# A change to a kernel

A Trainium2 kernel in raw Bass. Each change is traced through the code before it is run; then its result is given, and at the end why.

## The inputs

From the reference program:

~~~python
kernel_name = 'mk_gnn_preln_d4_gnn_r16_2e2a41'
~~~

The reference program's inputs, by name, type and shape:

~~~text
x: float32 [625, 768]
src: int32 [10000]
dst: int32 [10000]
edge_type_3: int32 [10000]
node_type_3: int32 [625]
L0_gnn_W1: float32 [768, 2048]
L0_gnn_a1_src: float32 [4, 512]
L0_gnn_a1_dst: float32 [4, 512]
L0_gnn_b1: float32 [2048]
L0_gnn_W2: float32 [2048, 768]
L0_gnn_a2_src: float32 [1, 768]
L0_gnn_a2_dst: float32 [1, 768]
L0_gnn_b2: float32 [768]
L1_gnn_W1: float32 [768, 2048]
L1_gnn_att_src1: float32 [4, 512]
L1_gnn_att_dst1: float32 [4, 512]
L1_gnn_b1: float32 [2048]
L1_gnn_W2: float32 [2048, 768]
L1_gnn_att_src2: float32 [1, 768]
L1_gnn_att_dst2: float32 [1, 768]
L1_gnn_b2: float32 [768]
L2_gnn_node_emb: float32 [3, 128]
L2_gnn_w_rel1: float32 [3, 896, 896]
L2_gnn_w_root1: float32 [896, 896]
L2_gnn_b1: float32 [896]
L2_gnn_w_rel2: float32 [3, 896, 768]
L2_gnn_w_root2: float32 [896, 768]
L2_gnn_b2: float32 [768]
L2_gnn_w_rel3: float32 [3, 768, 768]
L2_gnn_w_root3: float32 [768, 768]
L2_gnn_b3: float32 [768]
L3_gnn_W1: float32 [768, 768]
L3_gnn_a_src1: float32 [8, 96]
L3_gnn_a_dst1: float32 [8, 96]
L3_gnn_b1: float32 [768]
L3_gnn_W2: float32 [768, 768]
L3_gnn_a_src2: float32 [1, 768]
L3_gnn_a_dst2: float32 [1, 768]
L3_gnn_b2: float32 [768]
~~~

## The kernel

This version passes the check below. Parts that the changes do not touch are left out, as marked.

~~~python
import numpy as np
import concourse.bass as bass
from concourse import mybir
from contextlib import ExitStack
F32, F32R, F16, BF16 = mybir.dt.float32, mybir.dt.float32r, mybir.dt.float16, mybir.dt.bfloat16
U16, I32 = mybir.dt.uint16, mybir.dt.int32
ALU, ACT, AX = mybir.AluOpType, mybir.ActivationFunctionType, mybir.AxisListType
N, D, E, R, TD = 625, 768, 10000, 3, 128
NT = 5
P = N // NT
NP = 628
HC = NP // 2
ET = E // P
EG = 4
NG = ET // EG
BANK = 512
BANKS = 8
STAGED, SPLIT = 3 * 384, 5 * 384
LOADS = 4
WMAX = 384
SLOPE, EPS, ABSENT, FLOOR = 0.2, 1e-5, -1e37, -1e30
PASSES = ((0, 0), (0, 1), (1, 0))
GAT_HEADS = {0: (4, 512), 1: (4, 512), 3: (8, 96)}
RGCN_IN = {1: 7, 2: 7, 3: 6}
RGCN_CHUNKS = {1: ((0, 384), (384, 256), (640, 256)), 2: ((0, 384), (384, 384)), 3: ((0, 384), (384, 384))}
SCRATCH = 512
class Signals:
    def __init__(self, sems, known):
        self.sems, self.known, self.counts, self.seen = sems, known, dict.fromkeys(sems, 0), {}
    def up(self, name, *key, by=1):
        self.counts[name] += by
        self.seen[key] = (name, self.counts[name])
        return self.sems[name], by
    def same(self, key, *other):
        self.seen[other] = self.seen[key]
    def at(self, *key):
        name, value = self.known.get(key, (next(iter(self.sems)), 1))
        return self.sems[name], value
def groups(w):
    return ((0, 4, 256), (4, 1, 256)) if w <= 256 else ((0, 2, BANK), (2, 2, BANK), (4, 1, BANK))
def tick(l, h, t):
    if t == 0:
        yield ("mask_rows", l, h, 0)
    if 0 <= t < NT:
        yield ("score_rows", l, h, t)
    if t + 1 < NT:
        yield ("mask_rows", l, h, t + 1)
    if 1 <= t <= NT:
        yield ("softmax", l, h, t - 1)
    if 3 <= t < NT + 3:
        yield ("attention_T", l, h, t - 3)
def gat_steps(l):
    heads, dh = GAT_HEADS[l]
    if l == 3:
        yield ("project", l, 0, 384)
        yield ("rows", ("project", l, 0, 384))
        yield ("project", l, 1, 384)
        yield ("rows", ("project", l, 1, 384))
        for t in range(heads * NT + 3):
            h, d = t // NT, t % NT
            if t == 0:
                yield from (("scores", l, 0), ("mask_rows", l, 0, 0))
            if h < heads:
                yield ("score_rows", l, h, d)
                if d == NT - 1 and h + 1 < heads:
                    yield ("scores", l, h + 1)
            if t + 1 < heads * NT:
                yield ("mask_rows", l, (t + 1) // NT, (t + 1) % NT)
            if h > 1 and d == 2:
                yield ("elu_sum", l, h - 2, 0)
            if 0 < t <= heads * NT:
                yield ("softmax", l, (t - 1) // NT, (t - 1) % NT)
            if h > 1 and d == 2:
                yield ("elu_high", l, h - 2, 0)
            if t >= 3:
                yield ("attention_T", l, (t - 3) // NT, (t - 3) % NT)
            if h and d == 4:
                yield ("aggregate", l, h - 1, 0)
            if h > 1 and d == 1:
                yield ("elu", l, h - 2, 0)
        h = heads - 1
        yield ("aggregate", l, h, 0)
        yield from (("elu", l, h, 0), ("elu_sum", l, h, 0), ("elu_high", l, h, 0))
    else:
        for h in range(heads + 1):
            new = [("project", l, 2 * h + i, 256) for i in range(2)]
            old = h - 1
            if h < heads:
                yield new[0]
            if h:
                yield ("score_rows", l, old, 4)
                if h > 1:
                    yield ("elu_sum", l, h - 2, 3)
                yield ("softmax", l, old, 3)
                if h > 1:
                    yield ("elu_high", l, h - 2, 3)
            if h < heads:
                yield ("split", new[0], 1)
            if h:
                yield ("softmax", l, old, 4)
            if h < heads:
                yield ("rows", new[0])
            if h:
                for d in range(2, NT):
                    yield ("attention_T", l, old, d)
            if h < heads:
                yield new[1]
                yield ("rows", new[1])
            for f in range(4):
                if h:
                    yield ("aggregate", l, old, f)
                if h < heads:
                    if f == 0:
                        yield from (("scores", l, h), ("mask_rows", l, h, 0))
                    else:
                        yield from (("score_rows", l, h, f), ("mask_rows", l, h, f + 1))
                if h and f:
                    yield ("elu_sum", l, old, f - 1)
                if h < heads and f:
                    yield ("softmax", l, h, f - 1)
                if h and f:
                    yield ("elu_high", l, old, f - 1)
                if h:
                    yield ("elu", l, old, f)
                if h + 1 < heads and f == 1:
                    yield ("split", ("project", l, 2 * h + 2, 256), 0)
                if h < heads and f == 0:
                    yield from (("score_rows", l, h, 0), ("mask_rows", l, h, 1))
            if h < heads:
                yield ("attention_T", l, h, 0)
                yield ("attention_T", l, h, 1)
        yield from (("elu_sum", l, heads - 1, 3), ("elu_high", l, heads - 1, 3))
    h = heads
    for c in range(3):
        yield ("project2", l, c, 256)
        yield ("rows", ("project2", l, c, 256))
    yield ("scores", l, h)
    for t in range(NT + 3):
        yield from tick(l, h, t)
        if t >= 4:
            yield ("output", l, t - 4)
            if t > 4 and l != 3:
                yield ("norm_T", l + 1, t - 5)
    yield ("output", l, NT - 1)
    if l != 3:
        yield ("norm_T", l + 1, NT - 2)
        yield ("norm_T", l + 1, NT - 1)
def rgcn_steps():
    yield ("embed",)
    for i in (1, 2, 3):
        for c, (f0, w) in enumerate(RGCN_CHUNKS[i]):
            for r in range(R):
                yield ("relation", i, c, r, w)
                yield ("rows", ("relation", i, c, r, w))
                if i == 1 and c == 0:
                    for d in range(NT):
                        yield ("mean_T", r, d)
            if i < 3:
                for f in range(w // 128):
                    yield ("combine", i, c, f)
            else:
                yield ("combine_rows", c)
                for d in range(NT):
                    yield ("row_part", c, d)
                    if d and c:
                        yield ("norm_T", 3, d - 1)
    yield ("norm_T", 3, NT - 1)
def steps():
    yield ("bounds",)
    for d in range(NT):
        yield ("count", d)
        yield ("load_x", d)
        if d:
            yield ("norm_T", 0, d - 1)
    yield ("norm_T", 0, NT - 1)
    yield from gat_steps(0)
    yield from gat_steps(1)
    yield from rgcn_steps()
    yield ("graph_again",)
    yield from gat_steps(3)
def weight_tiles(I):
    out = {}
    for l, (heads, dh) in GAT_HEADS.items():
        w1, w2 = I[f"W1_{l}"], I[f"W2_{l}"]
        rows = 128 if l < 3 else 96
        for s in gat_steps(l):
            if s[0] == "project":
                c, w = s[2:]
                out[s] = [(w1[128 * k:128 * k + 128, c * w:c * w + w], 128, w) for k in range(6)]
            if s[0] == "project2":
                c, w = s[2:]
                out[s] = [(w2[rows * k:rows * k + rows, c * w:c * w + w], rows, w)
                          for k in range(heads * dh // rows)]
    for s in rgcn_steps():
        if s[0] == "relation":
            _, i, c, r, w = s
            f0 = RGCN_CHUNKS[i][c][0]
            out[s] = [(I[f"rel_{i}"][r, 128 * k:128 * k + 128, f0:f0 + w], 128, w) for k in range(RGCN_IN[i])]
        if s[0] == "combine":
            _, i, c, f = s
            f0 = RGCN_CHUNKS[i][c][0] + 128 * f
            out[s] = [(I[f"root_{i}"][128 * k:128 * k + 128, f0:f0 + 128], 128, 128) for k in range(RGCN_IN[i])]
        if s[0] == "combine_rows":
            f0, w = RGCN_CHUNKS[3][s[1]]
            out[s] = [(I["root_3"][128 * k:128 * k + 128, f0:f0 + w], 128, w) for k in range(RGCN_IN[3])]
    return out
def build(nc, I, out, known):
    ctx = ExitStack()
    with ctx:
        STEPS = list(steps())
        tiles_of = weight_tiles(I)
        first_tile, W = {}, []
        for s in STEPS:
            first_tile[s] = len(W)
            W += tiles_of.get(s, [])
        wend = {s: first_tile[s] + len(tiles_of.get(s, [])) for s in STEPS}
        def ring(columns):
            wide = next(first_tile[s] for s in STEPS if s[0] == "relation")
            at_col, before = [], []
            for n in range(len(W)):
                size = 256 if n < wide else WMAX
                i = (n if n < wide else n - wide) % (columns // size)
                at_col.append(i * size)
                over = [m for m in range(max(0, n - 16), n)
                        if at_col[m] < i * size + size and i * size < at_col[m] + (256 if m < wide else WMAX)]
                before.append(over[-1] if over else None)
            return at_col, before
        stage_col, stage_before = ring(STAGED)
        pair_col, pair_before = ring(SPLIT)
        def staged(n):
            _, rows, w = W[n]
            return stage[:rows, stage_col[n]:stage_col[n] + w]
        def pair(n, part, w=None):
            _, rows, width = W[n]
            return pairs[:rows, part, pair_col[n]:pair_col[n] + (w or width)]
        def split_limit(s):
            if s[0] == "split":
                used = first_tile[s[1]] + s[2]
            elif s[0] in ("combine", "combine_rows"):
                used = wend[s]
            elif s[0] == "rows":
                used = wend[s[1]]
            else:
                return 0
            return next((n for n in range(used, len(W)) if (pair_before[n] or 0) >= used), len(W))
        names = ["psum_filled", "psum_free_dve", "psum_free_act", "weights_used", "weights_hi", "weights_lo",
                 "hi_ready", "lo_ready", "rows_used", "norm_stats", "norm_rows", "norm_scale", "input_hi",
                 "input_lo", "scores_step", "score_rows", "mask_rows", "relu_rows", "masked", "exp_ready", "prob_step", "prob_ready",
                 "x_bias",
                 "att_hi", "att_lo", "elu_step", "elu_relu", "elu_exp", "x2_hi", "x2_lo", "dve_step",
                 "count_step", "bounds_step", "bounds", "bounds_rows", "count_rows", "edge_sums", "graph", "pool_const", "pool_step", "x_added", "embed", "embed_hi", "mean_step"]
        names += [f"onehot{i}" for i in range(EG)] + [f"onehot_used{i}" for i in range(EG)]
        dmas = ([f"weight_in{i}" for i in range(LOADS)] + [f"x_in{i}" for i in range(2)]
                + [f"x_out{i}" for i in range(2)] + [f"att_vec{i}" for i in range(2)]
                + ["edges_in", "bias_in", "bias2_in", "small_in", "counts_out0", "counts_out1", "counts_in", "graph_out0",
                   "graph_out1", "graph_in"])
        sems = {n: ctx.enter_context(nc.semaphore(n)) for n in names + dmas}
        G = Signals(sems, known)
        up, at = G.up, G.at
        base = -(-nc.sbuf_base // 32) * 32
        def sb(name, shape, dt, off):
            off = -(-off // 32) * 32
            return nc.alloc_sbuf_tensor_at(name, shape, dt, offset=base + off)
        tile_b = 2 * NP * 4
        XB = sb("XB", [128, 7, 2, NP], F32R, 0)
        o1 = 7 * tile_b
        XA = sb("XA", [128, 9, 2, NP], F32R, o1)
        og = o1 + 9 * tile_b
        def sg(name, shape, dt, size):
            nonlocal og
            t = sb(name, shape, dt, og)
            og += -(-size // 32) * 32
            return t
        Hg = sg("Hg", [P, NT, 2, 1024], F32R, NT * 2 * 1024 * 4)
        AT = sg("AT", [P, NT, 2, NP], F32R, NT * 2 * NP * 4)
        oprob = og
        prob = sg("prob", [P, NT, NP], F32, NT * NP * 4)
        Cg = sg("Cg", [P, NT, NP], U16, NT * NP * 2)
        negm = sg("negm", [P, NT, NP], BF16, NT * NP * 2)
        asb = sg("asb", [P, 2, NP], F32, 2 * NP * 4)
        b2b = sg("b2b", [P, D], F32, D * 4)
        ab = sg("ab", [P, 2, 2, WMAX], F32, 4 * WMAX * 4)
        mx = sg("mx", [P, NT], F32, 32)
        den = sg("den", [P, NT], F32, 32)
        rden = sg("rden", [P, NT], F32, 32)
        asp = sg("asp", [P, 2, 8, NT], F32, 2 * 8 * NT * 4)
        asq = sg("asq", [P, 2, NT], F32, 2 * NT * 4)
        ad8 = sg("ad8", [P, 2, NT], F32, 2 * NT * 4)
        asad = sg("asad", [P, 2, 2, NT], F32, 4 * NT * 4)
        junk = sg("junk", [P, 2, WMAX], BF16, 4 * WMAX)
        ol = o1 + 7 * tile_b
        MT = sb("MT", [P, R, NT, 2, NP], F32R, ol); ol += R * NT * 2 * NP * 4
        Hl = sb("Hl", [P, NT, R, 2, WMAX], F32R, ol); ol += NT * R * 2 * WMAX * 4
        cr_in = sb("cr_in", [P, NT, R * N], U16, 0)
        mean = sb("mean", [P, NT, N], F32, NT * R * N * 2)
        b3b = sb("b3b", [P, D], F32, 6 * tile_b)
        oc = o1
        def sc(name, shape, dt, size):
            nonlocal oc
            t = sb(name, shape, dt, oc)
            oc += -(-size // 32) * 32
            return t
        CW = R * N + 1
        iota32 = sc("iota32", [P, CW], I32, CW * 4)
        iota16 = sc("iota16", [P, CW], F16, CW * 2)
        srcs = sc("srcs", [P, EG, CW], F16, EG * CW * 2)
        dsts = sc("dsts", [P, EG, 128], F16, EG * 256)
        zero16 = sc("zero16", [1, BANK], F16, BANK * 2)
        gdst32 = sc("gdst32", [NG, EG * P], I32, EG * P * 4)
        gspan = sc("gspan", [NG, 2], F32, 8)
        gid32 = sc("gid32", [NG, 1], I32, 4)
        gid = sc("gid", [NG, 2], F32, 8)
        first32 = sc("first32", [NG, NT], I32, 4 * NT)
        first = sc("first", [NG, 2, NT], F32, 8 * NT)
        touch = sc("touch", [NG, 3, NT], F32, 12 * NT)
        reach = sc("reach", [1, 2, NT], F32, 8 * NT)
        span = sc("span", [1, 4, NT + 1], F32, 16 * NT + 16)
        bounds = sc("bounds", [1, 2, NT + 1], I32, 8 * NT + 8)
        cr = sc("cr", [P, 2, CW], U16, 2 * CW * 2)
        cn = sc("cn", [P, 2, NP], U16, 2 * NP * 2)
        edge32 = sc("edge32", [P, 3, ET], I32, 3 * ET * 4)
        edgef = sc("edgef", [P, 3, ET], F32, 3 * ET * 4)
        cnt = sc("cnt", [P, NT, R], F32, 60)
        cnt1 = sc("cnt1", [P, NT, R], F32, 60)
        got = sc("got", [P, NT, R], F32, 60)
        oa = -(-max(og, ol) // 32) * 32
        def sa(name, shape, dt, size):
            nonlocal oa
            t = sb(name, shape, dt, oa)
            oa += -(-size // 32) * 32
            return t
        stage = sa("stage", [128, STAGED], F32, STAGED * 4)
        pairs = sa("pairs", [128, 2, SPLIT], F32R, 2 * SPLIT * 4)
        ort = oa
        mn = sa("mn", [128, NP], F32, NP * 4)
        rl = sa("rl", [128, 2, NP], F32, 2 * NP * 4)
        msk = sa("msk", [P, 2, NP], F32, 2 * NP * 4)
        xl = sb("xl", [P, 2, D], F32, ort)
        xo = sb("xo", [P, 2, D], F32, ort + 2 * D * 4)
        assert 4 * D * 4 <= 5 * NP * 4
        hn = sa("hn", [P, D], F32, D * 4)
        ident = sa("ident", [128, 128], F32, 512)
        b1t = sa("b1t", [128, 16], F32, 64)
        bns = sa("bns", [P, 2, 2, 6], F32, 96)
        mv = sa("mv", [P, 2, 2], F32, 16)
        ve = sa("ve", [P, 2, 1], F32, 8)
        rstd = sa("rstd", [P, 2, 1], F32, 8)
        nb = sa("nb", [P, 2, 1], F32, 8)
        mhalf = sa("mhalf", [P, 1], F32, 4)
        inv = sa("inv", [P, NT, R], F32, 60)
        nti = sb("nti", [R, N], I32, oprob)
        ntf = sb("ntf", [R, N], F32, oprob + tile_b)
        nth = sb("nth", [R, NP], F32R, oprob + 2 * tile_b)
        emf = sb("emf", [R, TD], F32, oprob + 3 * tile_b)
        emh = sb("emh", [R, 2, TD], F32R, oprob + 3 * tile_b + 512)
        rid = sb("rid", [R, 1], F32, oprob + 3 * tile_b + 1536)
        rii = sb("rii", [R, 1], I32, oprob + 3 * tile_b + 1568)
        assert base + oa <= nc.sbuf_usable_end, (base + oa, nc.sbuf_usable_end)
        x_scr = nc.dram_tensor("x_scratch", [3, N, D], F32).ap()
        cr_scr = nc.dram_tensor("relation_counts", [N, CW], U16).ap()
        cn_scr = nc.dram_tensor("edge_counts", [N, NP], U16).ap()
        ps = ctx.enter_context(nc.psum_tensor("ps", [128, BANKS * BANK], F32))
        fill_of, place, user = {}, [], {}
        def slot(q):
            s0 = place[q] * BANK
            return ps[:, s0:min(s0 + 2 * BANK, BANKS * BANK)]
        def halves(q, rows, n=HC):
            return slot(q).rearrange("p (c n) -> p c n", c=2)[:rows, :, :n]
        def pitched(q):
            return slot(q)[:P, :NT * 128].rearrange("p (j c) -> p j c", j=NT)[:, :, :P]
        def h2(ap):
            return ap.rearrange("p (c n) -> p c n", c=2)
        def source(s):
            if s[0] == "project":
                return [(XB, k, 128) for k in range(6)]
            if s[0] == "project2":
                if s[1] == 3:
                    return [(XA, k, 96) for k in range(8)]
                return [(XA, k, 128) if k < 9 else (XB, k - 9, 128) for k in range(16)]
            return [((XB if s[1] == 2 else XA), k, 128) for k in range(RGCN_IN[s[1]])]
        def source_ready(s, k):
            if s[0] == "project":
                return ("input lo", s[1], NT - 1)
            if s[0] == "project2":
                return ("x2 lo", s[1], k) if s[1] == 3 else ("x2 lo", s[1], k // 4, k % 4)
            if s[1] == 1:
                return ("embed lo",) if k == 6 else ("input lo", 2, NT - 1)
            c = next(c for c, (f0, w) in enumerate(RGCN_CHUNKS[s[1] - 1]) if f0 <= 128 * k < f0 + w)
            return ("stage lo", s[1] - 1, c, k - RGCN_CHUNKS[s[1] - 1][c][0] // 128)
        def row_dest(s, s0, n, part, w):
            if s[0] == "project":
                c0 = s[2] * w % 1024
                return Hg[:, s0:s0 + n, part, c0:c0 + w]
            if s[0] == "project2":
                return Hg[:, s0:s0 + n, part, s[2] * w:s[2] * w + w]
            return Hl[:, s0:s0 + n, s[3], part, :w]
        def psum_rows(q, n, pitch, w):
            return slot(q)[:P, :n * pitch].rearrange("p (n c) -> p n c", n=n)[:, :, :w]
        def att_of(l, h):
            return XB if l == 3 and h % 2 else AT
        gat_projects = [s for s in STEPS if s[0] in ("project", "project2")]
        loads_x = [s for s in STEPS if s[0] in ("load_x", "output", "combine_rows")]
        def pieces(s):
            if s[0] == "project" and s[1] == 3:
                return [(4 * s[2] + i, 96 * i, 96) for i in range(4)]
            return [(s[2] if s[0] == "project2" else s[2] % 2, 0, s[3])]
        def last_piece(s):
            _, l, h = s
            heads = GAT_HEADS[l][0]
            if h == heads:
                return ("project2", l, 2, 256)
            return ("project", l, 2 * h + 1, 256) if l < 3 else ("project", l, h // 4, 384)
        heads_order = {s[1:]: i for i, s in enumerate(x for x in STEPS if x[0] == "scores")}
        soft_order = {s[1:]: i for i, s in enumerate(x for x in STEPS if x[0] == "softmax")}
        agg_order = {s[1:]: i for i, s in enumerate(x for x in STEPS if x[0] == "aggregate")}
        agg_list = list(agg_order)
        norm_order = {s[1:]: i for i, s in enumerate(x for x in STEPS if x[0] == "norm_T")}
        norm_list = list(norm_order)
        norm_of = {("load_x", d): (0, d) for d in range(NT)}
        norm_of.update({("output", l, d): (l + 1, d) for l in (0, 1) for d in range(NT)})
        norm_of.update({("row_part", 1, d): (3, d) for d in range(NT)})
        xr_keys = ([("load_x", d) for d in range(NT)] + [("output", 0, d) for d in range(NT)]
                   + [("output", 1, d) for d in range(NT)] + [("row_part", c, d) for c in range(2) for d in range(NT)]
                   + [("output", 3, d) for d in range(NT)])
# ... lines 425 to 427 left out
        def agg_key(l, h, f):
            return (l, h, f) if l < 3 else (l, h)
        def x2_place(l, h, f):
            if l == 3:
                return XA, h
            i = 4 * h + f
            return (XA, i) if i < 9 else (XB, i - 9)
        block = ctx.enter_context(nc.Block())
        @block.tensor
        def _(pe):
            mm = nc.tensor.matmul
            end = [0]
            def acquire(*key, banks=2):
                q = len(place)
                fill_of[key] = q
                start = end[0] if end[0] + banks <= BANKS else 0
                end[0] = start + banks
                place.append(start)
                mine = range(start, start + banks)
                for last_user in sorted({user[b] for b in mine if b in user}):
                    pe.wait_ge(*at("free", last_user))
                for b in mine:
                    user[b] = q
                return q
            pe.wait_ge(*at("ident",))
            for s in STEPS:
                kind = s[0]
                if kind in ("project", "project2", "relation"):
                    w = s[-1]
                    src = source(s)
# ... lines 458 to 460 left out
                    for k0 in range(0, len(src), 2):
# ... lines 462 to 486 left out
                        else:
                            last.then_inc(*up("weights_used", "weights used", n))
                elif kind == "scores":
                    q = acquire(*s)
                    pe.wait_ge(*at("scores col", *s[1:]))
                    hb = heads_order[s[1:]] % 2
                    for j in range(NT):
# ... lines 494 to 496 left out
                elif kind in ("attention_T", "mean_T"):
                    M = prob if kind == "attention_T" else mean
# ... lines 499 to 504 left out
                    last.then_inc(*up("psum_filled", "filled", *s))
                elif kind == "aggregate":
                    _, l, h, f = s
                    heads, dh = GAT_HEADS[l]
                    q = acquire(*s)
                    m = 128 if l < 3 else 96
# ... lines 511 to 520 left out
                elif kind == "output":
# ... lines 522 to 530 left out
                    last.then_inc(*up("psum_filled", "filled", *s))
                elif kind == "norm_T":
                    q = acquire(*s)
                    pe.wait_ge(*at("norm rows", *s[1:]))
# ... lines 535 to 640 left out
            def load_weights(upto):
                while loaded[0] < min(upto, len(W)):
                    n = loaded[0]
                    ap = W[n][0]
                    if stage_before[n] is not None:
                        sp.wait_ge(*at("weights lo", stage_before[n]))
                    sp.dma_start(staged(n), ap).then_inc(
                        *up(f"weight_in{n % LOADS}", "weights in", n, by=16))
                    loaded[0] += 1
# ... lines 650 to 668 left out
        def _(pool):
            split = [0]
            def split_lo(upto):
                while split[0] < min(upto, len(W)):
                    n = split[0]
                    pool.wait_ge(*at("weights hi", n))
                    nc.gpsimd.tensor_tensor(pair(n, 1), staged(n), pair(n, 0).bitcast(F32), ALU.subtract).then_inc(
                        *up("weights_lo", "weights lo", n))
                    split[0] += 1
            nc.gpsimd.memset(ident[:, :], 0.0).then_inc(*up("pool_const", "zeros"))
            pool.wait_ge(*at("zeros"))
# ... lines 680 to 704 left out
            for s in STEPS:
                kind = s[0]
                split_lo(split_limit(s))
                if kind == "mask_rows":
                    l, h, d = s[1:]
                    n = soft_order[s[1:]]
# ... lines 711 to 719 left out
                    nc.gpsimd.tensor_tensor(msk[:, n % 2, :N], asb[:, 1, :N], negm[:, d, :N], ALU.add).then_inc(
                        *up("mask_rows", "mask rows", n))
                elif kind == "softmax" and s[2] < GAT_HEADS[s[1]][0]:
                    l, h, d = s[1:]
                    pool.wait_ge(*at("rden", soft_order[s[1:]]))
                    nc.gpsimd.tensor_scalar(prob[:, d, :N], prob[:, d, :N], rden[:, d:d + 1], 1.0, ALU.mult,
                                            ALU.mult).then_inc(*up("prob_ready", "rows ready", "attention_T", l, h, d))
                elif kind == "output":
                    i = xr[s]
# ... lines 729 to 738 left out
        def _(act):
            A = nc.scalar.activation
            split = [0]
            def split_hi(upto):
                while split[0] < min(upto, len(W)):
                    n = split[0]
                    act.wait_ge(*at("weights in", n))
                    if pair_before[n] is not None:
                        act.wait_ge(*at("weights used", pair_before[n]))
                    A(pair(n, 0), staged(n), ACT.Copy).then_inc(
                        *up("weights_hi", "weights hi", n))
                    split[0] += 1
            def load_x(i):
                if i >= len(xr_keys):
                    return
                key = xr_keys[i]
                if i >= 2:
                    act.wait_ge(*at("x read", i - 2))
                kept = key[0] != "load_x" and key[:2] != ("output", 0)
                src = (x_scr[2] if key[:2] == ("output", 3) else
                       x_scr[0] if key[0] == "output" else x_scr[1]) if kept else I["x"]
# ... lines 760 to 767 left out
            def load_vectors(i):
                s = gat_projects[i]
                if i >= 2:
                    act.wait_ge(*at("vectors read", i - 2))
                w = s[3]
                for v, name in enumerate(("a1", "a2")[s[0] == "project2"] + x for x in ("src", "dst")):
                    src = I[f"{name}_{s[1]}"][s[2] * w:s[2] * w + w]
                    act.dma_start(ab[:, i % 2, v, :w], src.partition_broadcast(P)).then_inc(
                        *up(f"att_vec{i % 2}", "vectors in", i, v, by=16))
            def store_x(i, ap, dst):
                act.dma_start(dst, ap).then_inc(*up(f"x_out{i % 2}", "x stored", i, by=16))
            def norm_rows(n, x_ap):
                b = n % 2
                act.wait_ge(*at("norm shift", n))
                if n:
                    act.wait_ge(*at("filled", "norm_T", *norm_list[n - 1]))
                A(hn[:, :], x_ap, ACT.Relu, bias=nb[:, b, :], scale=rstd[:, b, :]).then_inc(
                    *up("norm_rows", "norm rows", *norm_list[n]))
            def row_hi(s, w):
                for g, (s0, ns, pitch) in enumerate(groups(w)):
                    act.wait_ge(*at("filled", "rows", s, g))
                    A(row_dest(s, s0, ns, 0, w), psum_rows(fill_of["rows", s, g], ns, pitch, w), ACT.Copy).then_inc(
                        *up("hi_ready", "rows hi", s, g))
            def transposed_hi(s, dest, name):
                d = s[-1]
                act.wait_ge(*at("filled", *s))
                A(dest[:P, 0:NT, 0, P * d:P * d + P], pitched(fill_of[s]), ACT.Copy).then_inc(
                    *up("att_hi", name + " hi", *s[1:]))
            act.dma_start(b1t[:, :16], I["b1_0"]).then_inc(*up("bias_in", "b1 in", 0, by=16))
            load_x(0)
            for s in STEPS:
                kind = s[0]
                split_hi(split_limit(s))
                if kind == "load_x":
                    i = xr[s]
                    load_x(i + 1)
                    norm_rows(s[1], xl[:, i % 2, :])
                    G.same(("norm rows", 0, s[1]), "x read", i)
# ... lines 806 to 821 left out
                elif kind == "norm_T":
                    l, d = s[1:]
                    X = XA if l == 2 else XB
# ... lines 825 to 828 left out
                elif kind == "rows":
# ... lines 830 to 839 left out
                    if kind != "relation":
# ... lines 841 to 843 left out
                        if kind == "project2" and s[2] == 0 and s[1] < 3:
                            act.wait_ge(*at("elu relu", agg_order[s[1], GAT_HEADS[s[1]][0] - 1, 3]))
                            bias = I[f"b1_{s[1] + 1}"]
                            act.dma_start(b1t[:, :bias.shape[1]], bias).then_inc(
                                *up("bias_in", "b1 in", s[1] + 1, by=16))
                elif kind == "scores":
                    l, h = s[1:]
                    n = heads_order[s[1:]]
# ... lines 852 to 856 left out
                    for i, scale in enumerate((1.0, SLOPE)):
                        A(asb[:, i, :N].rearrange("p (j c) -> p j c", j=NT), pitched(fill_of[s]), ACT.Copy,
                          scale=scale).then_inc(*up("score_rows", "scores", n, i))
                    G.same(("scores", n, 1), "score rows", l, h)
                    G.same(("scores", n, 1), "free", fill_of[s])
                    if h == GAT_HEADS[l][0]:
                        act.wait_ge(*at("x2 lo", *agg_key(*[k for k in agg_list if k[0] == l][-1])))
                        act.dma_start(b2b[:, :], I[f"b2_{l}"].partition_broadcast(P)).then_inc(
                            *up("bias2_in", "b2 in", l, by=16))
                        load_x(xr["output", l, 0])
                elif kind == "mask_rows":
                    l, h, d = s[1:]
                    n = soft_order[s[1:]]
                    act.wait_ge(*at("score rows", l, h))
                    act.wait_ge(*at("target scores", l, h))
                    if n >= NT:
                        act.wait_ge(*at("filled", "attention_T", *list(soft_order)[n - NT]))
                    A(prob[:, d, :N], asb[:, 0, :N], ACT.Relu, bias=ad8[:, heads_order[l, h] % 2, d:d + 1],
                      scale=1 - SLOPE).then_inc(*up("relu_rows", "relu rows", n))
                elif kind == "softmax":
                    l, h, d = s[1:]
                    n = soft_order[s[1:]]
                    act.wait_ge(*at("masked", n))
                    A(prob[:, d, :N], prob[:, d, :N], ACT.Exp, bias=mx[:, d:d + 1], scale=-1.0).then_inc(
                        *up("exp_ready", "exp", n))
                elif kind == "attention_T":
                    l, h, d = s[1:]
                    if d == 0:
                        if l == 3 and h < 2:
                            act.wait_ge(*at("filled", "rows", ("project", 3, 1, 384), 2))
                        elif l == 3:
                            act.wait_ge(*at("filled", "aggregate", l, h - 2, 0))
                        elif h or l:
                            prev = ("aggregate", l, h - 1, 3) if h else ("output", 0, NT - 1)
                            act.wait_ge(*at("filled", *prev))
                    transposed_hi(s, att_of(l, h), "att")
# ... lines 893 to 896 left out
                elif kind == "mean_T":
                    transposed_hi(s, MT[:, s[1]], "mean")
                elif kind == "elu":
                    l, h, f = s[1:]
                    n = agg_order[s[1:]]
                    m = 128 if l < 3 else 96
                    q = fill_of[("aggregate", *s[1:])]
                    act.wait_ge(*at("elu min", n))
                    bcol = 4 * h + f if l < 3 else h
                    if n >= 2:
                        act.wait_ge(*at("x2 lo", *agg_key(*agg_list[n - 2])))
                    A(h2(rl[:m, n % 2, :]), halves(q, m), ACT.Relu, bias=b1t[:m, bcol:bcol + 1]).then_inc(
                        *up("elu_relu", "elu relu", n))
                    G.same(("elu relu", n), "free", q)
                    A(mn[:m, :], mn[:m, :], ACT.Exp).then_inc(*up("elu_exp", "elu exp", n))
                elif kind == "elu_high":
                    l, h, f = s[1:]
                    n = agg_order[s[1:]]
                    m = 128 if l < 3 else 96
                    act.wait_ge(*at("elu sum", n))
                    X, xi = x2_place(l, h, f)
                    A(X[:m, xi, 0, :], rl[:m, n % 2, :], ACT.Copy).then_inc(*up("x2_hi", "x2 hi", n))
                elif kind == "output":
                    l, d = s[1:]
                    i = xr[s]
                    if d + 1 < NT:
                        load_x(i + 1)
                    if l < 3:
                        n = norm_order[norm_of[s]]
# ... lines 926 to 939 left out
                elif kind == "combine_rows":
                    if s[1] == 0:
                        act.wait_ge(*at("stage lo", 2, 1, 2))
                        act.dma_start(b3b[:, :], I["b3_3"].partition_broadcast(P)).then_inc(
                            *up("bias2_in", "b3 in", by=16))
                        load_x(xr["row_part", 0, 0])
                elif kind == "row_part":
                    c, d = s[1:]
                    i = xr[s]
                    if (c, d) != (1, NT - 1):
                        load_x(i + 1)
                    if c == 0:
                        act.wait_ge(*at("x added", i))
# ... lines 953 to 968 left out
        def _(dve):
            V = nc.vector
            last_tile = None
            junks = [0]
            def stats(n, x_ap):
                b = n % 2
                if n >= 2:
                    dve.wait_ge(*at("norm scale", n - 2))
                for i in range(2):
                    V.bn_stats(bns[:, b, i, :], x_ap[:, 384 * i:384 * i + 384]).then_inc(
                        *up("dve_step", "half stats", n, i))
                dve.wait_ge(*at("half stats", n, 1))
                V.bn_aggr(mv[:, b, :], bns[:, b, :, :].rearrange("p a c -> p (a c)")).then_inc(
                    *up("norm_stats", "norm stats", n))
            def minus_hi(out_ap, whole, hi_ap):
                return V.tensor_tensor(out_ap, whole, hi_ap.bitcast(F32), ALU.subtract)
            def finish_tile():
                nonlocal last_tile
                if last_tile is not None:
                    X, xi, m, b, hi, lo = last_tile
                    dve.wait_ge(*at(*hi))
                    minus_hi(X[:m, xi, 1, :], rl[:m, b, :], X[:m, xi, 0, :]).then_inc(*up("x2_lo", *lo))
                last_tile = None
            def transposed_lo(s, dest, name):
                d = s[-1]
                dve.wait_ge(*at(name + " hi", *s[1:]))
                c = slice(P * d, P * d + P)
                minus_hi(dest[:P, 0:NT, 1, c], pitched(fill_of[s]), dest[:P, 0:NT, 0, c]).then_inc(
                    *up("att_lo", name + " lo", *s[1:]))
                G.same((name + " lo", *s[1:]), "free", fill_of[s])
            def sum_relations(d):
# ... lines 1000 to 1003 left out
                T = V.tensor_tensor
# ... lines 1005 to 1015 left out
            def mask(again):
                for d in range(NT):
                    dve.wait_ge(*at("graph whole", d))
                    V.tensor_scalar(negm[:, d, :N], Cg[:, d, :N], 0.0, ABSENT, ALU.is_equal, ALU.mult).then_inc(
                        *up("graph", "mask", again, d))
            V.memset(cn[:, :, N:NP], 0).then_inc(*up("graph", "cn pad"))
            V.memset(AT[:, :, :, N:NP].bitcast(F32), 0.0).then_inc(*up("graph", "AT pad"))
            for s in STEPS:
                kind = s[0]
                if kind not in ("mask_rows", "score_rows", "softmax", "attention_T", "aggregate", "elu", "elu_high", "combine"):
                    finish_tile()
                if kind == "load_x":
                    i = xr[s]
                    dve.wait_ge(*at("x in", i))
                    stats(s[1], xl[:, i % 2, :])
                elif kind == "norm_T":
                    l, d = s[1:]
                    X = XA if l == 2 else XB
# ... lines 1034 to 1042 left out
                    def step(instruction):
                        key = ("bounds step", next(n))
                        instruction.then_inc(*up("bounds_step", *key))
                        dve.wait_ge(*at(*key))
# ... lines 1047 to 1118 left out
                elif kind == "rows":
# ... lines 1120 to 1158 left out
                    if kind != "relation":
                        G.same(("dot", junks[0] - 1), "vectors read", i)
                        G.same(("dot", junks[0] - 1), "dots", s)
                elif kind == "scores":
                    l, h = s[1:]
                    n = heads_order[s[1:]]
                    hb = n % 2
                    heads = GAT_HEADS[l][0]
                    dve.wait_ge(*at("dots", last_piece(s)))
                    if n >= 2:
                        dve.wait_ge(*at("filled", "scores", *list(heads_order)[n - 2]))
                    if h == heads:
                        V.tensor_tensor(asq[:, :, :], asp[:, :, 0, :], asp[:, :, 1, :], ALU.add).then_inc(
                            *up("scores_step", "two parts", l))
                        dve.wait_ge(*at("two parts", l))
                        V.tensor_tensor(asad[:, hb, :, :], asq[:, :, :], asp[:, :, 2, :], ALU.add).then_inc(
                            *up("scores_step", "scores col", l, h))
                    elif l < 3:
                        V.tensor_tensor(asad[:, hb, :, :], asp[:, :, 0, :], asp[:, :, 1, :], ALU.add).then_inc(
                            *up("scores_step", "scores col", l, h))
                    else:
                        V.tensor_copy(asad[:, hb, :, :], asp[:, :, h, :]).then_inc(
                            *up("scores_step", "scores col", l, h))
                    dve.wait_ge(*at("scores col", l, h))
                    if n >= 2:
                        prev = list(heads_order)[n - 2]
                        dve.wait_ge(*at("relu rows", soft_order[(*prev, NT - 1)]))
                    V.tensor_scalar(ad8[:, hb, :], asad[:, hb, 1, :], 1 - SLOPE, None, ALU.mult).then_inc(
                        *up("scores_step", "target scores", l, h))
                elif kind == "score_rows":
                    l, h, d = s[1:]
                    n = soft_order[s[1:]]
                    dve.wait_ge(*at("mask rows", n))
                    dve.wait_ge(*at("relu rows", n))
                    V.tensor_tensor_reduce(out=prob[:, d, :N], in0=prob[:, d, :N], in1=msk[:, n % 2, :N],
                                           scale=-1.0, scalar=-FLOOR, op0=ALU.add, op1=ALU.min,
                                           accum_out=mx[:, d:d + 1]).then_inc(*up("masked", "masked", n))
                elif kind == "softmax":
                    l, h, d = s[1:]
                    n = soft_order[s[1:]]
# ... lines 1199 to 1202 left out
                    if h == GAT_HEADS[l][0]:
                        G.same(("prob mass", n), "rows ready", "attention_T", l, h, d)
                    dve.wait_ge(*at("prob mass", n))
                    V.reciprocal(rden[:, d:d + 1], den[:, d:d + 1]).then_inc(*up("prob_step", "rden", n))
                elif kind == "attention_T":
                    transposed_lo(s, att_of(*s[1:3]), "att")
                elif kind == "mean_T":
                    transposed_lo(s, MT[:, s[1]], "mean")
                elif kind == "elu":
                    l, h, f = s[1:]
                    n = agg_order[s[1:]]
                    m = 128 if l < 3 else 96
                    q = fill_of[("aggregate", *s[1:])]
                    bcol = 4 * h + f if l < 3 else h
                    dve.wait_ge(*at("b1 in", l))
                    dve.wait_ge(*at("filled", "aggregate", *s[1:]))
                    if n:
                        dve.wait_ge(*at("elu sum", n - 1))
                    if (h, f) == (0, 0) and l:
                        for b in range(2):
                            dve.wait_ge(*at("x stored", xr[("output", 0, NT - 1) if l == 1 else
                                                           ("row_part", 1, NT - 1)] - b))
                    V.tensor_scalar(h2(mn[:m, :]), halves(q, m), b1t[:m, bcol:bcol + 1], 0.0, ALU.add,
                                    ALU.min).then_inc(*up("elu_step", "elu min", n))
                elif kind == "elu_sum":
                    l, h, f = s[1:]
                    n = agg_order[s[1:]]
                    m = 128 if l < 3 else 96
                    dve.wait_ge(*at("elu exp", n))
                    V.scalar_tensor_tensor(out=rl[:m, n % 2, :], in0=mn[:m, :], scalar=-1.0, in1=rl[:m, n % 2, :],
                                           op0=ALU.add, op1=ALU.add).then_inc(*up("elu_step", "elu sum", n))
                    last_tile = (*x2_place(l, h, f), m, n % 2, ("x2 hi", n), ("x2 lo", *agg_key(l, h, f)))
                elif kind == "output":
# ... lines 1236 to 1324 left out
def describe(nc, inputs):
    arrays = {}
    for name, a in inputs.items():
        arrays[name] = nc.dram_tensor(f"in_{name}", a.shape, mybir.dt.from_np(a.dtype), kind="ExternalInput").ap()
    return arrays, nc.dram_tensor("out_x", (N, D), F32, kind="ExternalOutput").ap()
# ... lines 1330 to 1338 left out
        rows = 128 if l < 3 else 96
# ... lines 1340 to 1349 left out
def kernel(**inputs):
    import concourse.bacc as bacc
    from concourse.bass_utils import run_bass_kernel_spmd
    arrays = laid_out({n: np.asarray(a) for n, a in inputs.items()})
    known = {}
    for _ in range(2):
        nc = bacc.Bacc("TRN2", target_bir_lowering=False, num_devices=1, dynamic_dma_scratch_size=SCRATCH)
        I, out = describe(nc, arrays)
        known = build(nc, I, out, known)
    r = run_bass_kernel_spmd(nc, [{f"in_{n}": a for n, a in arrays.items()}], core_ids=[0])
    return r.results[0]["out_x"]
~~~

## The check

Each version is built for the chip and then run in the instruction-level simulator with its race detector on. The run must end, and the outputs must be finite and agree with the reference within bounds. A version can fail by a data race, a semaphore race, a deadlock, NaN or inf, wrong values, a read of memory that it has not written, or a refusal by the build. The simulator fills memory that was never written with NaN and refuses most reads of bytes that still belong to an earlier tile.

## Change 1, to the kernel above

~~~diff
--- before.py
+++ after.py
@@ -83,53 +83,48 @@
         yield from (("elu", l, h, 0), ("elu_sum", l, h, 0), ("elu_high", l, h, 0))
     else:
         for h in range(heads + 1):
-            new = [("project", l, 2 * h + i, 256) for i in range(2)]
             old = h - 1
-            if h < heads:
-                yield new[0]
+            new = [("project", l, 2 * h + i, 256) for i in range(2)] if h < heads else []
+            yield from new[:1]
             if h:
-                yield ("score_rows", l, old, 4)
+                yield from (("score_rows", l, old, 2), ("mask_rows", l, old, 3))
+                if h > 1:
+                    yield ("elu_sum", l, h - 2, 2)
+                yield ("softmax", l, old, 1)
+                if h > 1:
+                    yield from (("elu_high", l, h - 2, 2), ("elu", l, h - 2, 3))
+                yield from (("score_rows", l, old, 3), ("mask_rows", l, old, 4))
                 if h > 1:
                     yield ("elu_sum", l, h - 2, 3)
-                yield ("softmax", l, old, 3)
+                yield ("softmax", l, old, 2)
                 if h > 1:
                     yield ("elu_high", l, h - 2, 3)
+                yield from (("score_rows", l, old, 4), ("softmax", l, old, 3), ("softmax", l, old, 4))
+                yield ("attention_T", l, old, 0)
+            yield from new[1:]
+            for p in new[:1]:
+                yield ("rows", p)
+            if h:
+                for d in range(1, NT):
+                    yield ("attention_T", l, old, d)
+            for p in new[1:]:
+                yield ("rows", p)
+            if h:
+                yield from (("aggregate", l, old, 0), ("aggregate", l, old, 1), ("elu", l, old, 0))
             if h < heads:
-                yield ("split", new[0], 1)
+                yield from (("scores", l, h), ("mask_rows", l, h, 0), ("score_rows", l, h, 0),
+                            ("mask_rows", l, h, 1))
             if h:
-                yield ("softmax", l, old, 4)
+                yield from (("aggregate", l, old, 2), ("elu_sum", l, old, 0), ("elu_high", l, old, 0),
+                            ("elu", l, old, 1))
             if h < heads:
-                yield ("rows", new[0])
+                yield from (("score_rows", l, h, 1), ("mask_rows", l, h, 2), ("softmax", l, h, 0))
             if h:
-                for d in range(2, NT):
-                    yield ("attention_T", l, old, d)
-            if h < heads:
-                yield new[1]
-                yield ("rows", new[1])
-            for f in range(4):
-                if h:
-                    yield ("aggregate", l, old, f)
-                if h < heads:
-                    if f == 0:
-                        yield from (("scores", l, h), ("mask_rows", l, h, 0))
-                    else:
-                        yield from (("score_rows", l, h, f), ("mask_rows", l, h, f + 1))
-                if h and f:
-                    yield ("elu_sum", l, old, f - 1)
-                if h < heads and f:
-                    yield ("softmax", l, h, f - 1)
-                if h and f:
-                    yield ("elu_high", l, old, f - 1)
-                if h:
-                    yield ("elu", l, old, f)
-                if h + 1 < heads and f == 1:
-                    yield ("split", ("project", l, 2 * h + 2, 256), 0)
-                if h < heads and f == 0:
-                    yield from (("score_rows", l, h, 0), ("mask_rows", l, h, 1))
-            if h < heads:
-                yield ("attention_T", l, h, 0)
-                yield ("attention_T", l, h, 1)
-        yield from (("elu_sum", l, heads - 1, 3), ("elu_high", l, heads - 1, 3))
+                yield from (("aggregate", l, old, 3), ("elu_sum", l, old, 1), ("elu_high", l, old, 1),
+                            ("elu", l, old, 2))
+        h = heads - 1
+        yield from (("elu_sum", l, h, 2), ("elu_high", l, h, 2), ("elu", l, h, 3), ("elu_sum", l, h, 3),
+                    ("elu_high", l, h, 3))
     h = heads
     for c in range(3):
         yield ("project2", l, c, 256)
@@ -169,9 +164,10 @@
     yield ("bounds",)
     for d in range(NT):
         yield ("count", d)
-        yield ("load_x", d)
-        if d:
-            yield ("norm_T", 0, d - 1)
+        for i in ((0, 1), (2, 3), (4,), (), ())[d]:
+            yield ("load_x", i)
+            if i:
+                yield ("norm_T", 0, i - 1)
     yield ("norm_T", 0, NT - 1)
     yield from gat_steps(0)
     yield from gat_steps(1)
~~~

### Trace

1. The diff, hunk by hunk.
- `gat_steps`, layers 0 and 1: `new` becomes empty at h = heads. Both `split` steps go. `score_rows` 2 to 4 and `softmax` 1 to 4 of head old move to the next trip, together with `attention_T` 0. `project` new[1] moves ahead of `rows` new[0], and `attention_T` 1 to 4 sit between `rows` new[0] and `rows` new[1]. `aggregate`, `elu`, `elu_sum` and `elu_high` are regrouped. Touched: PSUM banks through `acquire`, `prob`, `msk`, `mn`, `rl`, the `Hg` halves, the weight rings, and all their semaphores.
- `steps`: `load_x`/`norm_T` of layer 0 are moved to after counts 0, 1 and 2. Touched: `xl`, `hn`, `XB`, PSUM slots.
- No shape, allocation or semaphore name changes.

2. Every engine walks the same `STEPS`, so a wait on an earlier step is safe in principle. Danger lies in a wait whose signal comes from a later step. One known place is PE: `acquire` waits `at("free", last_user)`, while the free of a projection comes at its `rows` step.

3. The `steps` hunk first. The order is now count 0, load 0, load 1, norm_T 0, count 1, load 2, norm_T 1, load 3, norm_T 2, count 2, load 4, norm_T 3, count 3, count 4, norm_T 4. On ACT, `load_x(i + 1)` waits `at("x read", i - 1)`, which is set by `norm_rows` of load i-1, earlier in the same order. `norm_rows(1)` waits `filled norm_T (0,0)`, which PE issues after count 0 and after "norm rows" 0. `norm_rows(2)` waits norm_T (0,1), whose input is the rows of load 1. The relative order of loads and transposes is unchanged, so this part closes on the waits `at("filled", "norm_T", *norm_list[n - 1])` and `at("x read", i - 2)`. What `count` does is left out.

4. Weights. A 256-wide ring in `pairs` has 1920 // 256 = 7 slots. `split_limit` at `rows` of p returns wend[p] + 7, so before `rows` of new[0], only new[0]'s six tiles and one tile of new[1] are split. PE at `project` new[1] therefore stops until ACT and Pool reach `rows` new[0]. Can they? Before it on ACT stand the softmaxes and `attention_T` 0, whose fill PE issues before `project` new[1]. The ACT split itself waits for `weights in` and, of `weights used`, only for tiles below wend[new[0]]. It closes: PE waits, but ACT gets there.

5. `msk` and `prob` buffers. In trip h=1, `score_rows` 2 is followed by `mask_rows` 3, `softmax` 1, `score_rows` 3, `mask_rows` 4, `softmax` 2. `mask_rows` n on ACT waits `filled attention_T` of n - 5; for head 1, d=0 that is attention_T (head 0, 0), issued earlier in the trip. The Pool waits before writing `msk` are left out. On the printed waits the order is consistent.

6. `mn` and `rl`. `elu` n on DVE waits `elu sum` n - 1. In the new order, elu 0, elu_sum 0, elu_high 0, elu 1, elu_sum 1, elu_high 1, elu 2 follow; elu_sum 2, elu_high 2, elu 3 come in the next trip, and after the last trip explicitly. Each elu_sum n - 1 precedes elu n. ACT waits `x2 lo` of n - 2 before writing `rl`; `finish_tile` on DVE runs at the elu_sum of n - 1, or at any step kind outside its exclusion list, before elu n. Closed.

7. PSUM banks, trip h=1 of layer 0. A projection of width 256 has `groups(256)` = ((0, 4, 256), (4, 1, 256)): 4 × 256 = 1024 floats, two banks, and 256 floats, one more bank at least. Whether the second group takes one or two banks is in left-out lines; both cases follow. `attention_T` fills `pitched(q)`, 5 × 128 = 640 floats, so it needs two banks. The ring has `BANKS = 8`.

8. The PE order in the trip is p2 (new[0]), attention_T 0, p3 (new[1]), attention_T 1, 2, 3, 4, aggregates. With two banks for every fill, and p2's first group at banks 0-1: p2 g0 0-1, g1 2-3, attention_T 0 4-5, p3 g0 6-7, p3 g1 0-1, attention_T 1 2-3, attention_T 2 4-5, attention_T 3 6-7. Any other start only rotates this.
- p3 g1 waits for the free of p2 g0, signalled at `rows` p2: reachable, as in step 4.
- attention_T 1 waits for p2 g1, the same `rows` step, earlier in order.
- attention_T 2 waits for attention_T 0, freed by `att lo`.
- attention_T 3 waits for p3 g0.

9. Question: when is p3 g0 freed? Its consumers are the ACT `row_hi`, which waits `at("filled", "rows", s, g)`, and the DVE work under `kind == "rows"`, both at the step ("rows", p3). In the new order that step follows `attention_T` 4: `for d in range(1, NT): yield ("attention_T", l, old, d)` and only then `for p in new[1:]: yield ("rows", p)`. ACT reaches `attention_T` 3 before it, and `transposed_hi` begins with `act.wait_ge(*at("filled", *s))`. That fill is the one PE is holding back. DVE likewise waits in `transposed_lo` for `att hi` 3. The circle is PE → free of p3 g0 → ACT/DVE `rows` p3 → ACT `attention_T` 3 → PE fill of `attention_T` 3.

10. Does a one-bank second group break the circle? After p3, four transposes of two banks follow, eight banks in a ring of eight, and wrapping at the end only skips banks. Four consecutive contiguous two-bank fills after p3 must reach p3's three banks: p3 occupies the last three before them, leaving at most five banks, room for two transposes. So by attention_T 3 or sooner the wait meets p3. Bank size does not rescue it.

11. Does the old code avoid it? There `yield new[1]` was followed directly by `yield ("rows", new[1])`, after all of attention_T 2 to 4, so no transposed fill lay between a projection and its release. At h = 0 there are no transposes, and at h = heads `new` is empty. So the first meeting is h = 1 of layer 0. The Trainium skill's architecture page says each engine has its own instruction stream and synchronizes only through semaphores; it names nothing that would let ACT pass a blocked wait, and the queue of ScalarE is strict FIFO on its PSUM page.

12. Weighing: the `steps` hunk and the elu and softmax regrouping close on printed waits. The PSUM circle of step 9 does not depend on timing, since bank assignment is static. The two-pass `known` table resolves the free signal, so the build has no visible reason to refuse. The forecast is that execution stops in layer 0, trip h = 1, with PE waiting on `free` of ("rows", p3) and ACT on `filled attention_T`.

Verdict before the run: it deadlocks (chance of passing: 4 in 100).

### Result

The version deadlocked.

~~~text
DeadlockException: Deadlock detected!
simulate(): machine quiescent with 15 timeline(s) still parked — deadlock:
  Core 0: PE waits for DVE, DVE waits for ACT, ACT waits for PE.
  The program has branches, so an instruction said to be still to come may never run.
  Core 0: PE is stuck at I-829 (EventSemaphore, just before kernel.py:499): rows_used (Sem108) is 30 and must be >= 38. D
~~~

## Trying a fix

Step 9 found it: PE, stuck just before kernel.py:499, likely acquires `attention_T` 3. The `rows_used` wait, 30 against 38, is likely ten releases for each of three projections plus eight for p3's first group. A repair must release p3 before `attention_T` 3.

~~~diff
--- before.py
+++ after.py
@@ -106,8 +106,11 @@
                 yield ("rows", p)
             if h:
-                for d in range(1, NT):
+                for d in (1, 2):
                     yield ("attention_T", l, old, d)
             for p in new[1:]:
                 yield ("rows", p)
+            if h:
+                for d in range(3, NT):
+                    yield ("attention_T", l, old, d)
             if h:
                 yield from (("aggregate", l, old, 0), ("aggregate", l, old, 1), ("elu", l, old, 0))
~~~

After p3, two transposes take four banks. Beside p3's three or four, with a skipped bank at the wrap in the three-bank case, they fit in eight, so neither waits for p3. ACT and DVE then reach its `rows` before `attention_T` 3. Aggregates are released by earlier `elu` steps or by ones before `attention_T` 0, and the weight splits still close. The main risk is an unprinted `Hg` or `msk` wait that the first fault hid. Chance of passing: 85 in 100.

The patched version passed the check.

The run confirms that `("rows", p3)` between `attention_T` 2 and 3 cures the circle; nothing was run on a chip. The split of 30 and 38 into releases remains a guess at left-out lines. The try's sentence "A repair must release p3 before `attention_T` 3" is too strong: moving p3's `project` behind the transposes would open the circle too. The patch gives up having transposes 3 and 4 ahead of `rows` new[1]. The `steps` hunk was not tested alone.

## Why change 1 failed

The deciding rule comes from the code: a PSUM fill may wrap onto a projection's banks only if the ACT and DVE steps that drain them stand earlier in the order than those that consume the new fill. Before the change `("rows", new[1])` directly followed `new[1]`, which protected it. The waits are fixed in the program, so a chip would hang too (not run); the Trainium skill's hang page lists unsatisfiable waits as a usual cause.

The trace in hindsight. The forecast before the run was right, and by the true cause. Steps 8 to 10 decided it. The message does not show which size the second group has; step 10's count covers both, and so does the room that the patched version leaves with two transposes after p3.

Step 1 is false at "`score_rows` 2 to 4 and `softmax` 1 to 4 of head old move to the next trip": `score_rows` 4 and `softmax` 3 and 4 already stood in the next trip. What moved there are `score_rows` 2 and 3, `mask_rows` 3 and 4, `softmax` 1 and 2, and `attention_T` 0 and also 1.

That the free comes at the rows step (steps 2 and 9) rested on left-out lines; the wait on `rows_used` and the passing run support it. Step 5 left the Pool's waits open; the patched version keeps that order of `mask_rows` and passed, so in this check they raise no fault.

To carry over. When a reorder puts new PSUM fills between a projection and the step that drains it, count the ring's banks taken in between: if a fill wraps onto the undrained banks and the draining engines must first consume that fill, the program hangs.
